# A change to a kernel

A Trainium2 kernel in raw Bass. Each change is traced through the code before it is run; then its result is given, and at the end why.

## The inputs

The reference program's inputs, by name, type and shape:

~~~text
x: float32 [12500, 96]
src: int32 [412500]
dst: int32 [412500]
edge_attr_4: float32 [412500, 4]
edge_weight1: float32 [412500, 1]
L0_gnn_W_l0: float32 [1, 96]
L0_gnn_b_l0: float32 [96]
L0_gnn_W_l1: float32 [96, 96]
L0_gnn_b_l1: float32 [96]
L0_gnn_W00: float32 [96, 96]
L0_gnn_b00: float32 [96]
L0_gnn_W01: float32 [96, 96]
L0_gnn_b01: float32 [96]
L0_gnn_W10: float32 [96, 96]
L0_gnn_b10: float32 [96]
L0_gnn_W11: float32 [96, 96]
L0_gnn_b11: float32 [96]
L1_gnn_W_node: float32 [96, 96]
L1_gnn_b_node: float32 [96]
L1_gnn_g_node: float32 [96]
L1_gnn_beta_node: float32 [96]
L1_gnn_W_edge: float32 [4, 96]
L1_gnn_b_edge: float32 [96]
L1_gnn_g_edge: float32 [96]
L1_gnn_beta_edge: float32 [96]
L1_gnn_W_msg: float32 [288, 96]
L1_gnn_b_msg: float32 [96]
L1_gnn_g_msg: float32 [96]
L1_gnn_beta_msg: float32 [96]
~~~

## The kernel

This version passes the check below. Parts that the changes do not touch are left out, as marked.

~~~python
from contextlib import ExitStack
import concourse.bass as bass
from concourse import mybir
F32 = mybir.dt.float32
BF16 = mybir.dt.bfloat16
I32 = mybir.dt.int32
ALU = mybir.AluOpType
ACT = mybir.ActivationFunctionType
AX_X = mybir.AxisListType.X
P = 128
T = 26
W = 112
# ... lines 13 to 16 left out
V = 4
# ... lines 18 to 21 left out
Q = V * NC_
# ... lines 23 to 26 left out
def slabs_of(edges):
    return -(-edges // (T * P * V)) * V
def inner_steps(n, npad, slabs):
    halves, step = slabs // U, NODE_TILES * P
    steps = min((n * (halves - 1) // halves - P) // step, npad // step, halves - 1)
    return max(steps // (V // U) * (V // U), 0)
GROUPS = [(c, c) for c in range(NC_)]
BATCH = 8
HAND = [(V - 1, 15, ((1, 0, 48), (2, 48, 88), (3, 88, 128)))]
HAND_OF = {"conv0": 1, "conv1": 1, "last": 1}
def hand_rows(tiles, j):
    return [(HAND[h], h, lo, hi) for h in range(tiles) for at, lo, hi in HAND[h][2] if at == j]
def group_tiles(g):
    first, last = GROUPS[g]
    return CHUNKS[first][0], sum(CHUNKS[last])
def pool_tiles(tiles, j, g):
    by_hand = [t for slab, t, _ in HAND[:tiles] if slab == j]
# ... lines 44 to 67 left out
def staged(eng, iters, width, plan, ahead=None, start=None, side=()):
    parts = V // U
# ... lines 70 to 91 left out
    for q in range(max(lag for lag, _ in plan)):
# ... lines 93 to 98 left out
def gnn_kernel(nc, a, out):
    NPAD, C = a["x_rows"].shape
    N = a["nodes"]
    E = a["edges"]
    S = slabs_of(E)
    ITERS = S // V
# ... lines 105 to 107 left out
    EPAD = S * T * P
# ... lines 109 to 114 left out
    PAIRS = V // U
# ... lines 116 to 119 left out
    with ctx:
# ... lines 121 to 123 left out
        def pools(where, **banks):
            stage[0] += 1
            return {n: [where.enter_context(nc.psum_tensor(f"ps{stage[0]}_{n}{i}", [P, 512], F32)) for i in range(k)]
                    for n, k in banks.items()}
        class Sems(dict):
# ... lines 129 to 131 left out
            def __missing__(self, n):
                self[n] = nc.alloc_semaphore(f"{self.block}_{n}")
# ... lines 134 to 143 left out
        hand_i = [sb(f"hand_i{h}", [1, P], I32) for h in range(len(HAND))]
# ... lines 145 to 155 left out
        w_conv = [[sb(f"w_conv{l}_{i}", [C1, C]) for i in range(2)] for l in range(2)]
        b_conv = [[sb(f"b_conv{l}_{i}", [C, 1]) for i in range(2)] for l in range(2)]
# ... lines 158 to 182 left out
        early_idx = [sb(f"early_idx{j}", [P, T], I32) for j in range(V)]
        early_got = [sb(f"early_got{j}", [P, T * C]) for j in range(EARLY)]
        next_pass = {p: {f"idx{j}": nc.alloc_semaphore(f"{p}_idx{j}") for j in range(V)} for p in ("last", "conv1")}
        early = {n: nc.alloc_semaphore(f"early_{n}") for j in range(EARLY) for n in (f"got{j}{g}" for g in range(len(GROUPS)))}
        early |= {n: nc.alloc_semaphore(f"early_{n}") for n in ("const", "cols", "nearout", *(f"idx{j}" for j in range(V)))}
# ... lines 188 to 192 left out
        for l in range(2):
            for i in range(2):
                consts += [(w_conv[l][i], a[f"w_conv{l}_{i}"]), (b_conv[l][i], a[f"b_conv{l}_{i}"])]
        def load_slab_idx(sp, to, slab, sem):
            sp.dma_start(to[:], a["src_t"][bass.ds(slab, 1)].rearrange("s p t -> (s p) t")).then_inc(sem, 16)
        def gather(gp, table, to, index, t, sem):
            gp.indirect_dma_start(to[:, t * C:(t + 1) * C], None, table, bass.IndirectOffsetOnAxis(index[:, t:t + 1], 0)).then_inc(sem, 16)
# ... lines 200 to 215 left out
        class Preparation:
# ... lines 217 to 235 left out
            def loads(self, sp, s):
                dst_i, dst_n, heads, heads_s, due = self.dst_i, self.dst_n, self.heads, self.heads_s, self.due
                for j in range(V):
# ... lines 239 to 318 left out
        def edge_pass(name, table, y=None, split_edges=False, stats=False, last=False):
# ... lines 320 to 323 left out
            with ExitStack() as st:
# ... lines 325 to 339 left out
                got = early_got + [sb(f"{name}_got{j}", [P, T * C], F32, st) for j in range(EARLY, V)]
# ... lines 341 to 345 left out
                folded = sb(f"{name}_folded", [W, C1], F32, st)
                hot = [sb(f"{name}_hot{i}", [P, CH * P], BF16, st) for i in range(2)]
                dst = sb(f"{name}_dst", [P, T], F32, st)
                off = sb(f"{name}_off", [P, CH], F32, st)
                if last:
                    w_q = [sb(f"{name}_w_q{r}", [P, NC_ * C], F32, st) for r in range(U)]
                    sq = [sb(f"{name}_sq{i}", [P, CH * C], F32, st) for i in range(2)]
                    spread = sb("spread", [C, P], F32, st)
                    slab_sq = sb("slab_sq", [C, S], F32, st)
                    tot = sb("tot", [P, 2 * C], F32, st)
                    mom = sb("mom", [P, 2 * C], F32, st)
                    var = sb("var", [P, C], F32, st)
                    nf_in = sb("nf_in", [P, NODE_TILES * C], F32, st)
                    q_idx = sb(f"{name}_q_idx", [P, T], I32, st)
                WIDE, TW = 2 * NODE_TILES * C, 2 * NODE_TILES
                if stats:
                    srow = [row[r][0:KE, :] for r in range(U)]
                    feat = [sb(f"{name}_feat{i}", [C, CH * P], F32, st) for i in range(2)]
                    parts = sb(f"{name}_parts", [C, NC_ * 6], F32, st)
                    mv1 = sb(f"{name}_mv1", [C, 2], F32, st)
                    xs = sb("xs", [P, NODE_TILES * C], F32, st)
                    xt = sb("xt", [C1, STEP], F32, st)
                    parts_y = sb("parts_y", [P, NODE_TILES * 6], F32, st)
                    mv_y = sb("mv_y", [P, NODE_TILES * 2], F32, st)
                    rstd = sb("rstd", [P, NODE_TILES], F32, st)
                    shift = sb("shift", [P, NODE_TILES], F32, st)
                    nf = sb("nf", [P, NODE_TILES * C], F32, st)
                    nf_sq = sb("nf_sq", [P, NODE_TILES * C], F32, st)
                    zeros = sb("zeros", [C, STEP], F32, st)
                    none = sb("none", [1, C], F32, st)
                    rows_out = sb("pq_out", [P, 2, NODE_TILES * C], F32, st)
                if not last:
                    z = sb(f"{name}_z", [C1, STEP], F32, st)
                    END = STEPS - inner_steps(N, NPAD, S)
                    assert END % 2 == 0 and 2 * STEP <= 512
                    def end_part(at, n, parts=P):
                        return [got[V - 1 - w][0:parts, at:at + n] for w in range(END // 2)]
                    z_end, rows_end = end_part(0, 2 * STEP, C1), end_part(2 * STEP, 2 * WIDE)
                    if stats:
                        at = 2 * STEP + 2 * WIDE
                        xs_end, nf_end, sq_end = (end_part(at + i * WIDE, WIDE) for i in range(3))
                        at += 3 * WIDE
                        mv_end, parts_end = end_part(at, 2 * TW), end_part(at + 2 * TW, 6 * TW)
                        rstd_end, shift_end = end_part(at + 8 * TW, TW), end_part(at + 9 * TW, TW)
                if split_edges:
                    cols = sb("cols", [C, STEP], F32, st)
                    rows_out = sb("h1_out", [P, NODE_TILES * C], F32, st)
                ps = pools(st, hid=1, pre=2, win=2, own=1, **(dict(feat=1, node=1) if stats else dict(f=1, tot=1) if last else dict(node=1, e=1)))
                if split_edges:
                    pieces = -(-COLS // 512)
                    wide = -(-COLS // pieces)
                    cuts = [(x[:, 0:min(wide, COLS - c * wide)], slice(c * wide, min((c + 1) * wide, COLS)))
                            for c, x in enumerate([*ps["hid"], *ps["pre"], *ps["win"], *ps["node"], *ps["own"]][:pieces])]
                    assert len(cuts) == pieces and D * PIECE <= 512
                if split_edges:
                    base_bank, count_bank = ps["e"][0][:, 0:S], ps["e"][0][:, S:S + 4]
                iota = ps["own"][0][:, CH * C:CH * C + P]
                squares = ps["own"][0][:, 0:CH * C]
                turned = [x[:, 512 - W:512] for x in ps["win"]]
                s = Sems(st, name)
                s.update(early if split_edges else next_pass[name])
                following = None if last else next_pass["conv1" if split_edges else "last"]
                block = st.enter_context(nc.Block())
                NEAR = 3
                def left(k, q):
                    return Q * k + q - 1
                def turn(k, j):
                    return PAIRS * k + j // U
                def load_rows(sp, r, slab):
                    src, n = (ea_parts, 3 * D + 1) if last else (w_parts, 4)
                    at = bass.ds(slab * (T * P), T * P)
                    for i in range(3):
                        sp.dma_start(row[r][AT + i * n:AT + (i + 1) * n, :], src[:, at]).then_inc(s[f"row{r}"], 16)
                    if last:
                        sp.dma_start(row[r][KE:KE + 1, :], near[bass.ds(slab, 1), :]).then_inc(s[f"row{r}"], 16)
                    if stats:
                        for i in range(3):
                            n = 3 * D + 1
                            sp.dma_start(srow[r][i * n:(i + 1) * n, :], ea_parts[:, at]).then_inc(s[f"srow{r}"], 16)
                ROWS = 16 * (4 if last else 3)
# ... lines 426 to 432 stand in the diff
                        sp.nop(nofuse=True)
                        if not opening(k):
                            sp.wait_ge(s["add"], Q * (k - 1) + NC_ * slab + t // CH + 1)
                        sp.nop(nofuse=True)
                        for at in range(lo, hi, BATCH):
                            _, nodes = nc.values_load_multi_w_load_instructions(
                                hand_i[h][0:1, at:at + BATCH], engines=(mybir.EngineType.SP,), min_val=0, max_val=NPAD - 1,
                                skip_runtime_bounds_check_because="src names rows of the table, and the padding its last one")
                            for p, node in zip(range(at, at + BATCH), nodes):
                                sp.dma_start(got[slab][p:p + 1, t * C:(t + 1) * C], table[bass.ds(node, 1), :]).then_inc(s[f"hand{h}"], 16)
                        if hi == P and not final:
                            load_hand(sp, h, k + 1)
                w_hid = w_hid1 if last else w_hid0_at if stats else w_hid0
                def hidden(pe, r, q, n):
                    t0, nt = CHUNKS[q % NC_]
                    need(pe, s["rhid"], n)
                    if last:
                        need(pe, s["hot_t"], n)
                    pe.matmul(ps["hid"][0][0:HC, 0:nt * P], w_hid[:], row[r][AT:AT + K, t0 * P:(t0 + nt) * P],
                              start=True, stop=True).then_inc(s["hid"], 1)
                def features(pe, r, q, b, n, free):
                    t0, nt = CHUNKS[q % NC_]
                    need(pe, s["rf"], n)
                    pe.matmul(ps["feat"][0][0:C, 0:nt * P], w_hid1[0:KE, 0:C], srow[r][:, t0 * P:(t0 + nt) * P],
                              start=True, stop=True).then_inc(s["f"], 1)
                def relu_hidden(act, q, b, n, free):
                    nt = CHUNKS[q % NC_][1]
                    act.wait_ge(s["hid"], n + 1)
                    need(act, s["pre"], free)
                    act.activation(hid[b][0:C, 0:nt * P], ps["hid"][0][0:C, 0:nt * P], ACT.Relu).then_inc(s["rhid"], 1)
                def relu_features(act, q, b, n, free):
                    nt = CHUNKS[q % NC_][1]
                    act.wait_ge(s["f"], n + 1)
                    need(act, s["bn"], free)
                    act.activation(feat[b][:, 0:nt * P], ps["feat"][0][0:C, 0:nt * P], ACT.Relu).then_inc(s["rf"], 1)
                def tiles_of(x, nt, stride):
                    return x[:, 0:nt * stride].rearrange("p (t c) -> p t c", c=stride)[:, :, 0:C]
                def part_of(q, i, nt):
                    at = part[q % NB][:, i * CH * C1:i * CH * C1 + nt * C1]
                    return at.rearrange("p (t c) -> p t c", c=C1)
                def relu_message(act, q, b, n, free, part_free):
                    nt = CHUNKS[q % NC_][1]
                    m3 = tiles_of(ps["pre"][b], nt, C)
                    act.wait_ge(s["add"], n + 1)
                    if last:
                        need(act, s["sq"], free)
                        act.activation(tiles_of(msg[b], nt, C), m3, ACT.Relu).then_inc(s["msg"], 1)
                    need(act, s["seg"], part_free)
                    act.activation(part_of(q, 0, nt)[:, :, 0:C], m3, ACT.Relu).then_inc(s["part0"], 1)
                def subtract_first(v, q, b, n):
                    nt = CHUNKS[q % NC_][1]
                    v.wait_ge(s["part0"], n + 1)
                    m3 = tiles_of(ps["pre"][b], nt, C)
                    v.scalar_tensor_tensor(out=m3, in0=m3, scalar=0.0, in1=part_of(q, 0, nt)[:, :, 0:C],
                                           op0=ALU.max, op1=ALU.subtract).then_inc(s["rem"], 1)
                def second_part(act, q, b, n):
                    nt = CHUNKS[q % NC_][1]
                    act.wait_ge(s["rem"], n + 1)
                    act.copy(part_of(q, 1, nt)[:, :, 0:C], tiles_of(ps["pre"][b], nt, C)).then_inc(s["part1"], 1)
                def third_part(v, q, b, n):
                    nt = CHUNKS[q % NC_][1]
                    v.wait_ge(s["part1"], n + 1)
                    v.tensor_tensor(part_of(q, 2, nt)[:, :, 0:C], tiles_of(ps["pre"][b], nt, C), part_of(q, 1, nt)[:, :, 0:C],
                                    ALU.subtract).then_inc(s["part2"], 1)
                def sum_tile(pe, bank, hot_b, q, t, start, stop):
                    parts = part[q % NB][:].rearrange("p (i x) -> p i x", i=3)[:, :, t * C1:t * C1 + M]
                    return pe.matmul(bank[0:W, 0:3 * M].rearrange("p (i c) -> p i c", i=3), hot_b[:, t * W:(t + 1) * W], parts,
                                     start=start, stop=stop)
                def sum_columns(pe, bank, hot_b, q, t, start, stop):
                    for i in range(3):
                        mm = pe.matmul(bank[0:M, 0:P], part_of(q, i, CH)[:, t, 0:M], hot_b[:, t * P:(t + 1) * P],
                                       start=start and i == 0, stop=stop and i == 2)
                    return mm
                def square_message(act, q, b, n, sq_free):
                    nt = CHUNKS[q % NC_][1]
                    act.wait_ge(s["msg"], n + 1)
                    need(act, s["sumsq"], sq_free)
                    act.activation(tiles_of(sq[b], nt, C), tiles_of(msg[b], nt, C), ACT.Square).then_inc(s["sq"], 1)
                def batch_statistics(v, slab, q, b, n):
                    nt = CHUNKS[q % NC_][1]
                    c = q % NC_
                    v.wait_ge(s["rf"], n + 1)
                    if c == 0:
                        need(v, s["flush"], slab)
                    v.bn_stats(parts[:, c * 6:(c + 1) * 6], feat[b][:, 0:nt * P]).then_inc(s["bn"], 1)
                    if c == NC_ - 1:
                        v.wait_ge(s["bn"], n + 1)
                        need(v, s["keep"], slab)
                        v.nop(nofuse=True)
                        v.bn_aggr(mv1[:], parts[:]).then_inc(s["flush"], 1)
                        v.wait_ge(s["flush"], slab + 1)
                        v.tensor_copy(slab_mv[:, bass.ds(slab * 2, 2)], mv1[:]).then_inc(s["keep"], 1)
# ... lines 525 to 528 left out
                    v.tensor_tensor(at, at, got[j][:, t0 * C:(t0 + nt) * C], ALU.add).then_inc(s["add"], 1)
# ... lines 530 to 639 left out
                def node_cols(i):
                    return bass.ds(i * STEP, STEP)
                def node_y(i):
                    return y[:, bass.ds(i * (NODE_TILES * C), NODE_TILES * C)]
# ... lines 644 to 727 left out
                def residual(i):
# ... lines 729 to 734 left out
                    for t in range(NODE_TILES):
                        on_dve.of(v.bn_stats(parts_y[:, t * 6:(t + 1) * 6], y[:, bass.ds((i * NODE_TILES + t) * C, C)]))
# ... lines 737 to 740 left out
                def layer_norm(i):
# ... lines 742 to 748 left out
                    for t in range(NODE_TILES):
                        on_dve.of(v.tensor_scalar(xs[:, t * C:(t + 1) * C], y[:, bass.ds((i * NODE_TILES + t) * C, C)],
                                                  rstd[:, t:t + 1], shift[:, t:t + 1], ALU.mult, ALU.add))
                def relu_nf(i):
# ... lines 753 to 756 left out
                    for t in range(NODE_TILES):
                        on_dve.of(v.tensor_scalar(nf[:, t * C:(t + 1) * C], ps["node"][0][:, t * C:(t + 1) * C],
                                                  0.0, is_node[:, bass.ds(i * NODE_TILES + t, 1)], ALU.max, ALU.mult))
# ... lines 760 to 956 left out
                def node_steps(eng, lo, summed):
# ... lines 958 to 970 left out
                    if stages and lo < STEPS:
                        with eng.Fori(lo, STEPS) as i:
                            for _, stage in stages:
                                stage(i)
                def sync_windows(sp):
# ... lines 976 to 983 left out
                    def slab_idx(k, j):
                        if not opening(k):
                            landed(k, j)
                        load_idx(sp, j, k * V + j)
                    def next_idx(k, j, final):
                        if j + LEAD < V:
                            if not opening(k):
                                slab_idx(k, j + LEAD)
                        elif not final:
                            slab_idx(k + 1, j + LEAD - V)
                        elif not last:
                            landed(k + 1, j + LEAD - V)
                            load_slab_idx(sp, idx[j + LEAD - V], j + LEAD - V, following[f"idx{j + LEAD - V}"])
                    def slab_rows(k, j):
# ... lines 998 to 1001 left out
                        load_rows(sp, r, k * V + j)
                        if last:
                            free("pre", k, j)
                            _, firsts = nc.values_load_multi_w_load_instructions(
                                head_i[0:1, bass.ds((k * V + j) * NC_, NC_)], engines=(mybir.EngineType.SP,), min_val=0, max_val=N - R,
                                skip_runtime_bounds_check_because="head_i is clamped where it is made")
                            for c, h in enumerate(firsts):
                                sp.dma_start(w_q[r][C:C + R, c * C:(c + 1) * C], q_rows[bass.ds(h, R), :]).then_inc(s[f"q{r}"], 16)
                    if not split_edges:
                        for j in range(V - LEAD, V):
# ... lines 1012 to 1014 left out
                    def body(k, late, final=False):
# ... lines 1016 to 1019 left out
                        for j in range(V):
# ... lines 1021 to 1034 left out
                def load_piece(sp, k):
# ... lines 1036 to 1038 left out
                    sp.dma_start(e_f[:].rearrange("p (d i) -> p d i", d=D),
                                 a["ea_nat"][:, :, bass.ds(k * PIECE, PIECE)].rearrange("d p i -> p d i")).then_inc(s["ef"], 16)
                def store_parts(sp, k):
                    sp.wait_ge(s["estep"], k + 1)
                    sp.nop(nofuse=True)
                    for i in range(3):
                        sp.dma_start(ea_parts[i * D:(i + 1) * D, :].rearrange("d (p i) -> p d i", p=P)[:, :, bass.ds(k * PIECE, PIECE)],
# ... lines 1046 to 1064 left out
                def gpsimd_windows(gp):
# ... lines 1066 to 1075 left out
                    def body(k, near=False):
                        for j in range(V):
                            for g, (_, end) in enumerate(GROUPS):
# ... lines 1079 to 1095 left out
                def tensor_windows(pe):
                    def hidden_rows(k, q):
                        j, c, _, _ = chunk(q)
# ... lines 1099 to 1128 left out
                    def turn_window(k, q):
                        j, c, _, _ = chunk(q)
                        if c == NC_ - 1:
                            pe.wait_ge(s["wsum"], k * V + j + 1)
# ... lines 1133 to 1150 left out
                def vector_windows(v):
# ... lines 1152 to 1157 left out
                    def fold_window(k, q):
                        j, c, _, _ = chunk(q)
                        if c == NC_ - 1:
                            bank = ps["win"][j % U]
                            v.wait_ge(s["seg"], Q * k + q + 1)
                            need(v, s["turned"], k * V + j)
                            v.tensor_reduce(folded[:, 0:M], bank[0:W, 0:3 * M].rearrange("p (i c) -> p c i", i=3), AX_X,
                                            ALU.add).then_inc(s["wsum"], 1)
                    def add_window(k, q):
                        j, c, _, _ = chunk(q)
                        if c < NC_ - 1:
                            return
                        b = v.value_load(base_i[0:1, bass.ds(k * V + j, 1)], min_val=0, max_val=N - W)
                        r = j % U
                        v.wait_ge(s["turned"], k * V + j + 1)
                        need(v, s[f"win{1 - r}"], turn(k, j) + r)
                        at = sums[0:M, bass.ds(b, W)]
                        if last:
                            v.tensor_reduce(slab_sum[:, bass.ds(k * V + j, 1)], turned[r][0:C, :], AX_X, ALU.add).then_inc(s["ssum"], 1)
                        v.tensor_tensor(at, at, turned[r][0:M, :], ALU.add).then_inc(s[f"win{r}"], 1)
                    def one_hot(k, q):
                        j, _, t0, nt = chunk(q)
                        need(v, s["seg"], left(k, q))
                        v.tensor_tensor(hot[q % 2][:, 0:nt * W].rearrange("p (t w) -> p t w", w=W),
                                        iota[:, 0:W].unsqueeze(1).to_broadcast([P, nt, W]),
                                        rel[:, bass.ds((k * V + j) * T + t0, nt)].unsqueeze(2).to_broadcast([P, nt, W]),
                                        ALU.is_equal).then_inc(s["hot"], 1)
                    def add_rows(k, q):
                        j, c, _, _ = chunk(q)
                        for g, (start, _) in enumerate(GROUPS):
                            if c == start:
                                v.wait_ge(s[f"got{j}{g}"], 16 * len(pool_tiles(HANDS, j, g)) * (k + 1))
                        for h, (slab, t, _) in enumerate(HAND[:HANDS]):
                            if (slab, t // CH) == (j, c):
                                v.wait_ge(s[f"hand{h}"], 16 * P * (k + 1))
                        add_gathered(v, j, q, q % 2, Q * k + q)
                    def add_constants(k, q):
                        j, c, _, _ = chunk(q)
# ... lines 1196 to 1206 left out
                    if stats:
                        plan += [(0, lambda k, q: batch_statistics(v, k * V + chunk(q)[0], q, q % 2, Q * k + q))]
# ... lines 1209 to 1214 left out
                def sync_general(sp):
# ... lines 1216 to 1225 left out
                    def body(k):
                        if not opening(k):
                            sp.wait_ge(s["slab"], k)
# ... lines 1229 to 1231 left out
                    if split_edges:
                        for j in range(V):
# ... lines 1234 to 1240 left out
                def gpsimd_general(gp):
                    def body(k):
                        need(gp, s["slab"], k)
# ... lines 1244 to 1291 left out
                def vector_general(v):
                    if split_edges:
                        repeat(v, ITERS, lambda k: split_piece(v, k))
                    def body(k):
                        need(v, s["slab"], k)
                        v.tensor_scalar(dst[:], rel[:, bass.ds(k * T, T)], base_all[:, bass.ds(k, 1)], None,
# ... lines 1298 to 1301 left out
                        for c, (t0, nt) in enumerate(CHUNKS):
# ... lines 1303 to 1322 left out
                            with v.Fori(0, NW) as w:
                                v.tensor_scalar(off[:, 0:nt], dst[:, t0:t0 + nt], first[:, bass.ds(w, 1)], None,
# ... lines 1325 to 1331 left out
                                at = sums[0:M, bass.ds(w * P, P)]
# ... lines 1333 to 1336 left out
                        v.drain().then_inc(s["slab"], 1)
# ... lines 1338 to 1341 left out
                def both(eng, windows, general):
# ... lines 1343 to 1345 left out
                    def in_general():
                        general(eng)
                        node_steps(eng, 0, [(s["slab"], S)])
# ... lines 1349 to 1366 left out
                def _(sp):
# ... lines 1368 to 1385 left out
                def _(gp):
# ... lines 1387 to 1392 left out
                def _(pe):
# ... lines 1394 to 1407 left out
                def _(act):
# ... lines 1409 to 1432 left out
                def _(v):
# ... lines 1434 to 1456 left out
        def finish(y):
# ... lines 1458 to 1462 left out
            with ExitStack() as st:
# ... lines 1464 to 1485 left out
                def _(gp):
# ... lines 1487 to 1492 left out
                def _(pe):
# ... lines 1494 to 1507 left out
                def _(act):
# ... lines 1509 to 1524 left out
                def _(v):
# ... lines 1526 to 1543 left out
                                               op0=ALU.mult, op1=ALU.mult).then_inc(s["shift"], 1)
                    def normalize_last(h):
                        v.wait_ge(s["shift"], h + 1)
                        for t in shares(h)[1]:
                            v.tensor_scalar(tile(t), tile(t), rstd[:, t:t + 1], shift[:, t:t + 1],
                                            ALU.mult, ALU.add).then_inc(s["dve_n"], 1)
                    go, done = chain(v, s["dve"])
                    go(v.tensor_reduce(tmp[0:C, 8:9], slab_sum[:], AX_X, ALU.add))
                    go(v.memset(one_b[:], 0.0))
                    done()
                    go(v.memset(one_b[:, C1:C + 2], 1.0))
                    go(v.tensor_scalar(tmp[0:C, 9:10], tmp[0:C, 8:9], 1.0 / E, None, ALU.mult))
                    v.wait_ge(s["sq"], 1)
                    go(v.tensor_scalar(tmp[0:C, 10:11], ps["sq"][0][0:C, 0:1], 1.0 / E, None, ALU.mult))
                    done()
                    fold(v, go, done, s["f_in"], s["f_out"], tmp[0:C, 9:10], tmp[0:C, 10:11], gb_msg)
                    v.drain().then_inc(s["f_in"], 1)
                    go(v.tensor_scalar(w_fin[0:C, :], ident[0:C, 0:C], tmp[0:C, 4:5], None, ALU.mult))
                    v.wait_ge(s["f_pe"], 1)
                    go(v.tensor_copy(w_fin[C:C + 2, :], ps["f"][0][C:C + 2, 0:C]))
                    done()
                    v.drain().then_inc(s["w"], 1)
                    for g in range(GS + 3):
                        if g < GS:
                            add_products(g)
                        if 0 < g <= GS:
                            moments(g - 1)
                        if 1 < g <= GS + 1:
                            gather_moments(g - 2)
                        if g > 2 and (g - 3) % PAIRS_OF == PAIRS_OF - 1:
                            scales((g - 3) // PAIRS_OF)
                    normalize_last(HS - 1)
                @block.sync
                def _(sp):
                    for h in range(HS):
                        sp.wait_ge(s["n"], sum(len(shares(i)[0]) for i in range(h + 1)))
                        sp.wait_ge(s["pool"], sum(len(shares(i)[2]) for i in range(h + 1)))
                        if h == HS - 1:
                            sp.wait_ge(s["dve_n"], LAST_DVE)
                        sp.dma_start(out[h * TURN * P:(h + 1) * TURN * P, :].rearrange("(t p) c -> p t c", p=P),
                                     y[:, h * TURN * C:(h + 1) * TURN * C].rearrange("p (t c) -> p t c", c=C)).then_inc(s["out"], 16)
                    sp.wait_ge(s["out"], 16 * HS)
        edge_pass("conv0", a["x_rows"], split_edges=True)
        y = sb("y", [P, TILES * C])
        edge_pass("conv1", h1_rows, y, stats=True)
        edge_pass("last", p_rows, y, last=True)
        finish(y)
def kernel(x, src, dst, edge_attr_4, edge_weight1, **w):
    import numpy as np
    import concourse.bacc as bacc
    from concourse.bass_utils import run_bass_kernel_spmd
    N, C = x.shape
    E = src.shape[0]
    S = slabs_of(E)
    EPAD = S * T * P
    NPAD = -(-N // (UN * NODE_TILES * P)) * UN * NODE_TILES * P
    f32 = np.float32
    def padded(v, n, fill):
        v = np.asarray(v)
        return np.concatenate([v, np.full((n - v.shape[0],) + v.shape[1:], fill, v.dtype)])
    def row(v):
        return np.asarray(v).reshape(1, -1)
    def col(v):
        return np.asarray(v).reshape(-1, 1)
    def parts_of(W, b):
        return np.tile(np.concatenate([W, W, W, b]), (3, 1))
    D = edge_attr_4.shape[1]
    rows = padded(x, NPAD, 0)
    src_p = padded(src, EPAD, NPAD - 1).reshape(S, T, P)
    dst_p = padded(dst, EPAD, -1).reshape(S, T, P)
    heads = dst_p[:, ::CH, 0]
    first_iter = S // U - inner_steps(N, NPAD, S)
    due = ((np.arange(S) // U - first_iter + 1) * NODE_TILES * P).astype(f32).reshape(1, -1)
    tail = np.zeros((3 * (3 * D + 1) + 1, R), f32)
    tail[3 * D] = -np.arange(R)
    tail[-1] = 1
    W_msg = np.asarray(w["L1_gnn_W_msg"])
    zero = np.zeros((1, C), f32)
    arrays = {
        "x_rows": rows,
# ... lines 1624 to 1630 stand in the diff
        "heads_s": heads,
        "due": due,
        "w_nat": padded(edge_weight1, EPAD, 0).reshape(1, P, -1),
        "ea_nat": padded(edge_attr_4, EPAD, 0).T.reshape(D, P, -1),
        "is_edge": (np.arange(EPAD) < E).astype(mybir.dt.np(BF16)).reshape(1, -1),
        "ident": np.eye(P, dtype=f32),
        "node_row": np.tile(np.arange(P, dtype=f32), (P, 1)),
        "is_node": (np.arange(NPAD) < N).astype(f32).reshape(-1, P).T,
        "first": np.tile(np.arange(0, NPAD, P, dtype=f32), (P, 1)),
        "w_hid0": parts_of(w["L0_gnn_W_l0"], row(w["L0_gnn_b_l0"])),
        "w_e0": np.concatenate([w["L0_gnn_W_l1"], row(w["L0_gnn_b_l1"])]),
        "w_hid1": parts_of(w["L1_gnn_W_edge"], row(w["L1_gnn_b_edge"])),
        "pick0": np.repeat(np.eye(3, dtype=f32), 4, axis=0),
        "pick1": np.repeat(np.eye(3, dtype=f32), 3 * D + 1, axis=0),
        "tail": tail,
        "w_msg_e": W_msg[2 * C:],
        "b_msg": row(w["L1_gnn_b_msg"]),
        "w_wide": np.concatenate([np.concatenate([W_msg[:C], W_msg[C:2 * C], w["L1_gnn_W_node"]], axis=1),
                                  np.concatenate([zero, zero, row(w["L1_gnn_b_node"])], axis=1)]),
        "gb_edge": np.concatenate([col(w["L1_gnn_g_edge"]), col(w["L1_gnn_beta_edge"])], axis=1),
        "gb_msg": np.concatenate([col(w["L1_gnn_g_msg"]), col(w["L1_gnn_beta_msg"])], axis=1),
        "gb_node": np.concatenate([row(w["L1_gnn_g_node"]), row(w["L1_gnn_beta_node"])], axis=1),
    }
    for l in range(2):
        for i in range(2):
            arrays[f"w_conv{l}_{i}"] = np.concatenate([w[f"L0_gnn_W{l}{i}"], row(w[f"L0_gnn_b{l}{i}"])])
            arrays[f"b_conv{l}_{i}"] = col(w[f"L0_gnn_b{l}{i}"])
    arrays = {f"in_{n}": np.ascontiguousarray(v) for n, v in arrays.items()}
    nc = bacc.Bacc("TRN2", target_bir_lowering=False, num_devices=1)
    aps = {n: nc.dram_tensor(n, v.shape, mybir.dt.from_np(v.dtype), kind="ExternalInput").ap() for n, v in arrays.items()}
    out = nc.dram_tensor("out", (NPAD, C), F32, kind="ExternalOutput").ap()
    gnn_kernel(nc, {n[3:]: v for n, v in aps.items()} | {"edges": E, "nodes": N}, out)
    r = run_bass_kernel_spmd(nc, [arrays], core_ids=[0])
    return r.results[0]["out"][:N]
~~~

## The check

Each version is built for the chip and then run in the instruction-level simulator with its race detector on. The run must end, and the outputs must be finite and agree with the reference within bounds. A version can fail by a data race, a semaphore race, a deadlock, NaN or inf, wrong values, a read of memory that it has not written, or a refusal by the build. The simulator fills memory that was never written with NaN and refuses most reads of bytes that still belong to an earlier tile.

## Change 1, to the kernel above

~~~diff
--- before.py
+++ after.py
@@ -426,7 +426,9 @@
                 def load_idx(sp, j, slab):
                     load_slab_idx(sp, idx[j], slab, s[f"idx{j}"])
                 def load_hand(sp, h, k):
-                    sp.dma_start(hand_i[h][:], a["hand"][:, bass.ds((k * len(HAND) + h) * P, P)]).then_inc(s[f"hand_idx{h}"], 16)
+                    slab, t, _ = HAND[h]
+                    sp.dma_start(hand_i[h][:].rearrange("o (p i) -> o p i", i=1),
+                                 a["src_t"][bass.ds(k * V + slab, 1), :, t:t + 1]).then_inc(s[f"hand_idx{h}"], 16)
                 def fetch_rows(sp, k, j, final):
                     for (slab, t, _), h, lo, hi in hand_rows(HANDS, j):
                         sp.wait_ge(s[f"hand_idx{h}"], 16 * (k + 1))
@@ -1624,7 +1626,6 @@
         "x_tiles": rows.reshape(-1, P, C).transpose(1, 0, 2).reshape(P, -1),
         "x_cols": rows.T,
         "src_t": src_p.transpose(0, 2, 1),
-        "hand": np.stack([src_p[slab::V, t] for slab, t, _ in HAND], axis=1).reshape(1, -1),
         "dst_t": dst_p.transpose(2, 0, 1).reshape(P, S * T),
         "dst_n": dst_p.reshape(S, T * P),
         "heads": heads.reshape(1, -1),
~~~

### Trace

1. The hunks.
   - Hunk 1, `load_hand`: the DMA's destination `hand_i[h][:]`, a `[1, P]` I32 tile, is viewed as `[1, P, 1]`. The source moves from `a["hand"]` to `a["src_t"][bass.ds(k * V + slab, 1), :, t:t + 1]`. The semaphore `hand_idx{h}` and its 16 stay.
   - Hunk 2: the host array `"hand"` is removed from `arrays`.

2. Is the new source the same data? The host has `src_p` of shape (S, T, P), and `"src_t": src_p.transpose(0, 2, 1)` of shape (S, P, T), made contiguous by `np.ascontiguousarray`. The new read gives `src_t[4k + 3, p, 15] = src_p[4k + 3, 15, p]`. The old array stacked `src_p[3::4, 15]` to shape (ITERS, 1, P), flattened it, and read it from `(k * 1 + 0) * 128`. That gives `src_p[3 + 4k, 15, p]`.
   - k = 0: both give slab 3, tile 15.
   - k = 5: both give slab 23; the old offset is 640.
   - Last, k = ITERS - 1: slab 4*ITERS - 1 = S - 1, since `ITERS = S // V`, and S is a multiple of V by `slabs_of`.
   
   The values are equal on every trip.

3. Bounds. `slab` = 3 and `t` = 15 come from `HAND[0]` = (3, 15, ...), and T = 26, so `15:16` is inside the row. Can k run past the end? The reload is guarded by `if hi == P and not final: load_hand(sp, h, k + 1)`, so k + 1 stays within ITERS - 1 where `final` marks the last trip. The old source had the same number of trips. The calls that make the first load are in left-out lines; the function signature they use is unchanged.

4. Shapes and legality. The source is [1, 128, 1]: a register-held start, then step 26 with count 128, then step 1 with count 1. The destination `"o (p i) -> o p i", i=1` is [1, 128, 1]. Both have 128 elements of 4 bytes. Does the SBUF side step partitions in a later dimension? No: dim 0 is the single partition, and the 128 is a step of one element inside its row. That satisfies the Trainium skill's DMA page, which takes the partition from dim 0 only. The destination runs 128 * 4 = 512 bytes, exactly the tile, and names each element once.

5. Dtype. `load_slab_idx` already loads `src_t` into `idx` tiles, and the printed `early_idx` are I32. The old `hand` came from the same `src_p`, so its dtype matches `src_t`. No cast arises, so issuing on SP is legal.

6. Descriptors. Each 4-byte element is its own run, since the source step is 26 elements, 104 bytes. The Trainium skill's DMA page says that a strided last dimension lowers to one descriptor per element, and sets the limit at 65,535 per engine. Here the slowest non-size-1 dimension is 128 on both sides, so k = 16 and each engine gets 8 data descriptors plus the completion one. This is slow but far below the limit. The trailing dimension of size 1 is formally contiguous in both patterns. Whether the builder objects to strided elements of 4 bytes is not settled by the skill, and no printed line shows such an objection.

7. Semaphore. The DMA still adds 16 once all its parts have landed. The consumer is `sp.wait_ge(s[f"hand_idx{h}"], 16 * (k + 1))`. At k = 0 it needs 16, at k = 1 it needs 32, and at k = 5 it needs 96. One load is issued per k, and the next only after the wait for the previous in `fetch_rows`, so two loads never share the count in flight. The larger number of descriptors does not change the full count.

8. Overwrite of `hand_i`. Could the slower DMA for k + 1 overwrite indices still to be read? It is issued after the loop that ends at `hi == P`, the j = 3 share 88..128, whose batches are read by SP into registers before the row DMAs that use them. The shares 0..48 and 48..88 came earlier on the same sequencer, at j = 0 and j = 2. The register values must be in hand before each row DMA can be issued, so all 128 reads precede the reload.

9. Source writers. `src_t` is an `ExternalInput`; every printed access to it is a read, so the extra reader alongside `load_slab_idx` makes no conflict.

10. Names. `slab, t, _ = HAND[h]` are locals of `load_hand`; they do not disturb `t` and `slab` in `fetch_rows`. `V` is the global 4, and `k * V + slab` has the form already used in `load_idx(sp, j, k * V + j)`. No printed line still uses `a["hand"]`; a use in left-out lines cannot be judged.

11. Weighing. No fault was found. The riskiest access is the strided element read of `src_t`. Its values close on `"src_t": src_p.transpose(0, 2, 1)`, and its completion on the wait for `16 * (k + 1)`. What remains is a possible refusal by the builder of the strided pattern. The forecast is that the version passes.

Verdict before the run: it passes the check (chance of passing: 86 in 100).

### Result

The version was refused by the build.

~~~text
ValueError: Your last dimension for in_src_t ap.ap=[[26, 128]] isn't contiguous! This results in O(n) DMAs for 1 element each. Fix or silence with `dma_start(..., allow_slow_non_contiguous=True)` or `with nc.allow_non_contiguous_dma(reason=...)`, which add [1, 1] padding
  line 1367, in both: in_windows()
  line 1346, in in_windows: windows(eng)
  line 1016, in sync_windows: load_hand(sp, h, 0)
  line 430, in load_hand: sp.dma_start(hand_i[h][:].rearrange("o (p i) -> o p i", i=1),
~~~

## Trying a fix

The build stops at `load_hand(sp, h, 0)`, on the source. In `src_t`, shaped (S, P, T), the slice `:, t:t + 1` keeps one word of each 26-word row. Without its dimensions of size 1 it is `[[26, 128]]`: 128 words, 26 apart. Step 6 had the stride but took the trailing size-1 dimension for contiguous; the builder drops it. The change's `a["src_t"]` line set this off. Without the silencing option, a repair must give the source a contiguous last dimension. Reordering `src_t` would break the rows that `load_slab_idx` reads, and a whole slab would need 13,312 bytes in one partition. Words 15 and 16 together form a contiguous run of two; `hand_i` then holds pairs, and `fetch_rows` must take the first of each.

~~~diff
--- before.py
+++ after.py
@@ -142,5 +142,5 @@
         base_all = sb("base_all", [P, S])
         fits = sb("fits", [1, 1], I32)
-        hand_i = [sb(f"hand_i{h}", [1, P], I32) for h in range(len(HAND))]
+        hand_i = [sb(f"hand_i{h}", [1, 2 * P], I32) for h in range(len(HAND))]
         ident = sb("ident", [P, P])
         node_row = sb("node_row", [P, P])
@@ -428,6 +428,6 @@
                 def load_hand(sp, h, k):
                     slab, t, _ = HAND[h]
-                    sp.dma_start(hand_i[h][:].rearrange("o (p i) -> o p i", i=1),
-                                 a["src_t"][bass.ds(k * V + slab, 1), :, t:t + 1]).then_inc(s[f"hand_idx{h}"], 16)
+                    sp.dma_start(hand_i[h][:].rearrange("o (p i) -> o p i", i=2),
+                                 a["src_t"][bass.ds(k * V + slab, 1), :, t:t + 2]).then_inc(s[f"hand_idx{h}"], 16)
                 def fetch_rows(sp, k, j, final):
                     for (slab, t, _), h, lo, hi in hand_rows(HANDS, j):
@@ -437,9 +437,9 @@
                             sp.wait_ge(s["add"], Q * (k - 1) + NC_ * slab + t // CH + 1)
                         sp.nop(nofuse=True)
-                        for at in range(lo, hi, BATCH):
+                        for at in range(lo, hi, BATCH // 2):
                             _, nodes = nc.values_load_multi_w_load_instructions(
-                                hand_i[h][0:1, at:at + BATCH], engines=(mybir.EngineType.SP,), min_val=0, max_val=NPAD - 1,
+                                hand_i[h][0:1, 2 * at:2 * at + BATCH], engines=(mybir.EngineType.SP,), min_val=0, max_val=NPAD - 1,
                                 skip_runtime_bounds_check_because="src names rows of the table, and the padding its last one")
-                            for p, node in zip(range(at, at + BATCH), nodes):
+                            for p, node in zip(range(at, at + BATCH // 2), nodes[::2]):
                                 sp.dma_start(got[slab][p:p + 1, t * C:(t + 1) * C], table[bass.ds(node, 1), :]).then_inc(s[f"hand{h}"], 16)
                         if hi == P and not final:
~~~

The source becomes `[[26, 128], [1, 2]]`, whose last dimension is contiguous. Each load still reads eight adjacent words; positions 0, 2, 4 and 6 are tile 15 for four rows. The bounds 0, 48, 88 and 128 divide by four, so 128 row DMAs and `16 * P` stand. Tile 16's words are valid indices and go unused. Risks are 512 more bytes per partition, twice the register loads, and left-out users of `hand_i`; a pass is likely. Chance of passing: 80 in 100.

The patched version passed the check.

The run confirms that a contiguous last dimension satisfies the build and that taking every second value keeps the outputs within bounds; the patched version was not run on a chip. The patch cures the fault for the check, with no allowance and no added wait, though 128 short runs per load remain. It gives up 512 bytes per partition and reads tile 16's unused words. A `HAND` tile of 25 would overrun `t:t + 2`. The message also offers an explicit allowance, so the contiguous source is a choice and not the only possible repair. No other printed line needs mending.

## Why change 1 failed

The deciding rule comes from the message: in a raw Bass kernel like this one, the last step left in the DRAM source, once dimensions of size 1 are gone, must not skip over elements unless the call, or a `with` block around it, gives an allowance. A view of the destination cannot alter the source's step. Before the change, the packed `hand` array protected these lines, with 128 contiguous elements per load. By the host code the refused version names the same values, though it never ran; the Trainium skill's DMA page treats such a pattern as a matter of cost and advises rearranging.

On a chip. The build refuses this version, so no program exists and nothing reaches a chip.

The trace in hindsight. Step 6 went wrong. After working out the stride it wrote "The trailing dimension of size 1 is formally contiguous in both patterns", and then passed over the builder's objection because "no printed line shows such an objection", closing on an absence. The printed diff held the warning: a contiguous slice of `a["hand"]` gives way to one column of a wider tensor, in a plain `dma_start`. `load_slab_idx` takes whole slabs of that tensor, so its last dimension stays contiguous.

Step 8 misread `HAND`: the share 0..48 carries j = 1, not j = 0; the shares come at j = 1, 2 and 3. Its ordering argument survives. Steps 2, 4 and 7 recount correctly. Step 11 named the right access and the residual risk, yet ranked the risk as minor.

To carry over. When, in a raw Bass kernel like this one, a DMA source in DRAM becomes strided, as when a packed row gives way to a single column of a wider tensor, reduce the pattern without its size-1 dimensions and look at the last step left: if it skips over elements, this builder refuses the `dma_start`, even where every address is right, unless the call or a `with` block around it gives the explicit allowance.
